# A change to a kernel

A Trainium2 kernel in raw Bass. Each change is traced through the code before it is run; then its result is given, and at the end why.

## The inputs

From the reference program:

~~~python
kernel_name = 'mk_xattn_seq_d4_seqx_r8_91b437'
~~~

The reference program's inputs, by name, type and shape:

~~~text
x: float32 [32, 64, 128]
ctx_1024: float32 [32, 64, 128]
mask_SxS2_ik0: int32 [64, 64]
mask_Bx1x1xS2_if1: int32 [32, 1, 1, 64]
mask_Bx1xSxS2_ff0: float32 [32, 1, 64, 64]
L0_xattn_Wq: float32 [128, 128]
L0_xattn_bq: float32 [128]
L0_xattn_Wk: float32 [128, 128]
L0_xattn_bk: float32 [128]
L0_xattn_Wv: float32 [128, 128]
L0_xattn_bv: float32 [128]
L0_xattn_Wo: float32 [128, 128]
L0_xattn_bo: float32 [128]
L0_xattn_ln_gamma: float32 [128]
L0_xattn_ln_beta: float32 [128]
L1_xattn_self_wq: float32 [128, 128]
L1_xattn_self_bq: float32 [128]
L1_xattn_self_wk: float32 [128, 128]
L1_xattn_self_bk: float32 [128]
L1_xattn_self_wv: float32 [128, 128]
L1_xattn_self_bv: float32 [128]
L1_xattn_self_wo: float32 [128, 128]
L1_xattn_self_bo: float32 [128]
L1_xattn_cross_wq: float32 [128, 128]
L1_xattn_cross_bq: float32 [128]
L1_xattn_cross_wk: float32 [128, 128]
L1_xattn_cross_bk: float32 [128]
L1_xattn_cross_wv: float32 [128, 128]
L1_xattn_cross_bv: float32 [128]
L1_xattn_cross_wo: float32 [128, 128]
L1_xattn_cross_bo: float32 [128]
L1_xattn_ff_w1: float32 [128, 512]
L1_xattn_ff_b1: float32 [512]
L1_xattn_ff_w2: float32 [512, 128]
L1_xattn_ff_b2: float32 [128]
L1_xattn_n1_g: float32 [128]
L1_xattn_n1_b: float32 [128]
L1_xattn_n2_g: float32 [128]
L1_xattn_n2_b: float32 [128]
L1_xattn_n3_g: float32 [128]
L1_xattn_n3_b: float32 [128]
L2_xattn_Wt: float32 [128, 128]
L2_xattn_bt: float32 [128]
L2_xattn_Wv: float32 [128, 128]
L2_xattn_bv: float32 [128]
L2_xattn_Wg: float32 [128, 256]
L2_xattn_bg: float32 [128]
L2_xattn_gamma: float32 [128]
L2_xattn_beta: float32 [128]
L3_xattn_ln1_w: float32 [128]
L3_xattn_ln2_w: float32 [128]
L3_xattn_Wq: float32 [128, 1024]
L3_xattn_Wk: float32 [128, 256]
L3_xattn_Wv: float32 [128, 256]
L3_xattn_Wo: float32 [1024, 128]
L3_xattn_Wgate: float32 [128, 512]
L3_xattn_Wup: float32 [128, 512]
L3_xattn_Wdown: float32 [512, 128]
~~~

## The kernel

This version passes the check below. Parts that the changes do not touch are left out, as marked.

~~~python
from contextlib import ExitStack
import numpy as np
import concourse.bass as bass
from concourse import mybir
F32 = mybir.dt.float32
BF16 = mybir.dt.bfloat16
I32 = mybir.dt.int32
ALU = mybir.AluOpType
ACT = mybir.ActivationFunctionType
AX = mybir.AxisListType
B, S, D = 32, 64, 128
H, DH = 16, 8
GB = 4
GT = GB * S
NG = B // GB
NT = B * S // 128
TG = GT // 128
NPH = 3
NP = H // 2
FF = 512
FT = FF // 128
NKV, HD3 = 4, 64
NQ3 = H // 2
MASKED = -float(2 ** 60)
LN_EPS, RMS_EPS, Q_EPS = 1e-5, 1e-6, 1e-5
SC8 = float(DH) ** -0.5
CV = {n: i for i, n in enumerate(
    ["g0", "b0"] + [f"{k}{p}" for p in range(NPH) for k in ("bq", "bk", "bv")] + [f"b1_{i}" for i in range(FT)]
    + ["bt", "bvis", "bg", "ln1", "ln2"] + [f"hm{c}" for c in range(4)])}
RV = {n: i for i, n in enumerate(["bo0", "bo1", "bo2", "b2", "g1", "be1", "g2", "be2", "g3", "be3", "g4", "be4"])}
C_ID, C_E2, C_E1, C_SA, C_SB, C_S2, C_ROPEQ, C_COS, C_SIN, C_END = 0, 128, 256, 384, 512, 640, 768, 896, 960, 1024
NSEL = 6
NK3 = NKV * HD3
RG = 4
VIS = 8
WARM = 9
S_BANK, PT_BANK, A_BANK, N_BANK, SUM_BANK = (0, 1, 2, 3), (4, 5), 6, 7, 5
UP_BANK, FIN_BANK, DOWN_BANK = ((1, 2), (3, 0)), 6, 5
RING3 = (7, 4, 1, 2, 3, 0, 6, 5)
def constants():
    c = np.zeros((128, C_END), np.float32)
    p = np.arange(128)
    c[p, C_ID + p] = 1.0
    for col in range(128):
        c[p % S == col % S, C_E2 + col] = 1.0
        c[(p < S) & (p % S == col % S), C_E1 + col] = 1.0
        c[p % 32 == col % S, C_SA + col] = 1.0
        c[p % 32 == col % S - 32, C_SB + col] = 1.0
        c[p % 32 == col // S, C_S2 + col] = 1.0
    inv = (np.float32(1.0) / np.float32(10000.0) ** (np.arange(0, HD3, 2, dtype=np.float32) / np.float32(HD3)))
    ang = np.arange(S, dtype=np.float32)[:, None] * inv[None, :].astype(np.float32)
    ang = np.concatenate([ang, ang], -1)
    cos, sin = np.cos(ang).T.astype(np.float32), np.sin(ang).T.astype(np.float32)
    sin = np.concatenate([-sin[:HD3 // 2], sin[HD3 // 2:]], 0)
    c[:, C_ROPEQ:C_ROPEQ + 2 * S] = np.tile(np.concatenate([cos, -sin], 1), (2, 1)) * np.float32(HD3 ** -0.5)
    c[:, C_COS:C_COS + HD3] = np.concatenate([cos.T, cos.T], 0)
    c[:, C_SIN:C_SIN + HD3] = np.concatenate([sin.T, sin.T], 0)
    return c
def build(nc, dr, out):
    with ExitStack() as ctx:
        def sb(name, shape, dt=F32):
            return ctx.enter_context(nc.sbuf_tensor(name, shape, dt))
        def sem(name):
            return ctx.enter_context(nc.semaphore(name))
        x_all = sb("x_all", [128, NT, D])
        wide = sb("wide", [128, 2 * GB * H * S])
        q3x = sb("q3x", [128, 2048])
        k3 = wide[:, 4096:6144].rearrange("p (g c a k) -> p g c a k", g=2, c=2, a=2)
        kcs = wide[:, 6144:6656].rearrange("p (t n) -> p t n", t=TG)
        xn_all = wide[:, 0:NT * D].rearrange("p (n d) -> p n d", d=D)
        ctx_t = wide[:, 2048:4096]
        r_op = wide[:, 4096:6144].rearrange("p (a c k) -> p a c k", a=2, c=4)
        k_t = wide[:, 6144:6656].rearrange("p (a k) -> p a k", a=2)
        blocks = sb("blocks", [128, 3584])
        v3 = blocks[:, 0:1024].rearrange("p (g t n) -> p g t n", g=2, t=TG)
        v_bd = blocks[:, 0:3072].rearrange("p (a b d) -> p a b d", a=3, b=GB * NP)
        q3 = [[t.rearrange("p (c m q) -> p c m q", c=2, m=4) for t in half]
              for half in ((wide[:, 0:2048], wide[:, 2048:4096]), (blocks[:, 1024:3072], q3x[:, :]))]
        q_t = blocks[:, 3072:3584].rearrange("p (a q) -> p a q", a=2)
        late = sb("late", [128, 2 * 8 * GT])
        a3_t = late[:, :].rearrange("p (a n q) -> p a n q", a=2, n=8)
        m3 = late[:, 0:B * S].rearrange("p (b k) -> p b k", b=B)
        mcross = late[:, B * S:B * S + NT * S].bitcast(I32).rearrange("p (n k) -> p n k", k=S)
        ctx_tok = sb("ctx_tok", [128, NT, D])
        cst = sb("cst", [128, C_END])
        cv = sb("cv", [128, len(CV)])
        rv = sb("rv", [128, len(RV), D])
        idb = sb("idb", [128, NSEL, 128], BF16)
        ones = sb("ones", [128, 128])
        wa = sb("wa", [128, NPH, 4, 128])
        w1 = sb("w1", [128, FF])
        w2 = sb("w2", [128, FT, D])
        wl2 = sb("wl2", [128, 4, D])
        wq3 = sb("wq3", [128, NQ3, 128])
        wk3 = sb("wk3", [128, NK3])
        wv3 = sb("wv3", [128, NKV * HD3])
        wo3 = sb("wo3", [128, 8, D])
        wg3 = sb("wg3", [128, 2, FF])
        wd3 = sb("wd3", [128, FT, D])
        mself = sb("mself", [128, 2, S], I32)
        bself = sb("bself", [128, 2, S], BF16)
        bcross = sb("bcross", [128, NT, S], BF16)
        m3a = sb("m3a", [128, B, S], BF16)
        m3b = sb("m3b", [128, B, S], BF16)
        neghalf = sb("neghalf", [128, 64])
        qs = sb("qs", [128, 4])
        qg = sb("qg", [128, 4, 4])
        in_t = sb("in_t", [128, 2, GT])
        negm = sb("negm", [128, 4, NP], BF16)
        probs = sb("probs", [128, 2, 512])
        probs_t = sb("probs_t", [128, 2, 512])
        o_t = sb("o_t", [128, 2, 4 * 128])
        rden = sb("rden", [128, 2, 16, 2])
        a_tok = sb("a_tok", [128, 2, TG, 128])
        a_t = sb("a_t", [128, 2, GT])
        resb = sb("resb", [128, 2, TG, D])
        y = sb("y", [128, 2, TG, D])
        yg = sb("yg", [128, 2, TG, D])
        st = sb("st", [128, 2, TG, 6])
        mv = sb("mv", [128, 2, TG, 2])
        veps = sb("veps", [128, 2, TG])
        rstd = sb("rstd", [128, 2, TG])
        shared = sb("shared", [128, 4096])
        pt = shared[:, :].rearrange("p (a r n) -> p a r n", a=2, r=RG)
        h_t = shared[:, 0:2048].rearrange("p (a i q) -> p a i q", a=2, i=FT)
        p3 = sb("p3", [128, 3, 512])
        vpool = sb("vpool", [128, B])
        vmean = sb("vmean", [128, B])
        vp = sb("vp", [128, B])
        gv = sb("gv", [128, B])
        tp_t = sb("tp_t", [128, 2, GT])
        agm = sb("agm", [128, 2, GB])
        agm2 = sb("agm2", [128, 2, GB])
        ex = sb("ex", [128, 2, GB, S])
        exs = sb("exs", [128, 2, GB])
        exr = sb("exr", [128, 2, GB])
        gvr = sb("gvr", [128, 2, GB])
        vpr = sb("vpr", [128, 2, GB])
        gp = sb("gp", [128, 2, GT])
        gate = sb("gate", [128, 2, GT])
        wvis = sb("wvis", [128, 2, GT])
        fus = sb("fus", [128, 2, GT])
        fused = wide[:, 7168:7680].rearrange("p (a n) -> p a n", a=2)
        yn2 = wide[:, 7680:8192].rearrange("p (a t d) -> p a t d", a=2, t=TG)
        xl_t = a_t
        st2 = sb("st2", [128, 2, TG, 6])
        mv2 = sb("mv2", [128, 2, TG, 2])
        veps2 = sb("veps2", [128, 2, TG])
        rstd2 = sb("rstd2", [128, 2, TG])
        agp = o_t
        vph = sb("vph", [128, B])
        bgh = sb("bgh", [128, 1])
        sq = sb("sq", [128, 2, D])
        ss3 = sb("ss3", [128, 2, 4])
        ms3 = sb("ms3", [128, 2, 4])
        rs3 = sb("rs3", [128, 2, 4])
        hn = shared[:, 2048:3072].rearrange("p (a i d) -> p a i d", a=2, i=4)
        hn_t = shared[:, 3072:4096].rearrange("p (a n) -> p a n", a=2)
        kc = sb("kc", [128, TG, NK3])
        ks = wa[:, :, :, :].rearrange("p a b c -> p (a b c)")[:, FT * GT:FT * GT + TG * NK3]\
            .rearrange("p (t n) -> p t n", t=TG)
        mx3 = sb("mx3", [128, 3, NP])
        sm3 = sb("sm3", [128, 3, NP])
        rc3 = sb("rc3", [128, 3, NP])
        h3 = wa[:, :, :, :].rearrange("p a b c -> p (a b c)")[:, 0:FT * GT].rearrange("p (n q) -> p n q", n=FT)
        th = (w1[:, :], w2[:, :, :].rearrange("p a b -> p (a b)"))
        hm_t = in_t
        hm = a_tok
        sqm = y[:, 0, :, :]
        ssm = sb("ssm", [128, 2, TG])
        msm = sb("msm", [128, 2, TG])
        rsm = sb("rsm", [128, 2, TG])
        ps = ctx.enter_context(nc.psum_tensor("ps", [128, 8, 512], F32))
        ident = cst[:, C_ID:C_ID + 128]
        N, QSUM = ps[:, N_BANK, :], ps[:, SUM_BANK, :]
        def a_bank(w):
            return ps[:, N_BANK if w == 1 else A_BANK, :]
        def col(name):
            i = CV[name]
            return cv[:, i:i + 1]
        head_masks = cv[:, CV["hm0"]:CV["hm0"] + 4]
        def row(name, n=TG):
            return rv[:, RV[name], :].unsqueeze(1).to_broadcast([128, n, D])
        names = """ld_x0 ld_x ld_small ld_cst ld_rv ld_w0 ld_wa ld_ctx0 ld_ctx ld_w ld_m ld_w3 cst_bf quant q_sum q_abs q_gam q_gc ones_set pz
            ln0_mv ln0_ve ln0_r ln0 m_bias m3_split
            pe_in act_in pe_qk act_q dve_k pool_k pe_v dve_v pe_s dve_max pe_sm act_exp pe_pt act_pt pe_pv act_ot
            pe_ot dve_rc dve_atok pe_at act_at pe_o pool_res dve_y dve_st dve_mv dve_ve pool_r pool_yn pool_yg pool_x
            f_in f_ine f_h f_g f_o f_y f_st f_mv f_ve f_r f_yn f_x f_res
            v_sum v_mean v_pe v_evac v_half g_max g_max2 g_exp g_er g_sc g_gm g_gp g_sig g_w g_fm g_f
            g_st g_mv g_ve g_r g_yn g_yg g_x
            h_sq h_ms h_r h_n p_use d_use a_use d_kr d_ks s3 s3m s3x s3e s3s s3r s3n t3 t3e pv3 pv3e
            m_sq m_ms m_r m_n m_th st_out""".split()
        sm = {n: sem(n) for n in names}
        block = ctx.enter_context(nc.Block())
        HALVES = (
            (("s0", 0), ("s1", 0), ("pv0", -1), ("pv1", -1), ("l_in", 2), ("md", -2), ("l_text", 2), ("out", -1),
             ("l_gate", 2), ("t0", 0), ("in", 1), ("t1", 0), ("k", 1), ("q0", 1), ("q1", 1)),
            (("s0", 0), ("s1", 0), ("pv0", -1), ("pv1", -1), ("m_in", -1), ("kt", 1), ("ks", 1), ("q2", 1), ("q3", 1),
             ("out", -1), ("v", 1), ("mg0", -1), ("mu0", -1), ("l_back", 2), ("t0", 0), ("mg1", -1), ("mu1", -1), ("t1", 0)),
        )
        OPENING = (
            (("s0", 0), ("s1", 0), ("l_back", 1), ("l_in", 2), ("l_text", 2), ("l_gate", 2), ("t0", 0), ("t1", 0)),
            (("s0", 0), ("s1", 0), ("pv0", -1), ("pv1", -1), ("in", 1), ("out", -1), ("k", 1), ("q0", 1), ("q1", 1),
             ("l_back", 2), ("kt", 1), ("ks", 1), ("q2", 1), ("q3", 1), ("v", 1), ("t0", 0), ("t1", 0)),
        )
        ENDING = (
            (("pv0", -1), ("pv1", -1), ("out", -1), ("md", -2)),
            (("s0", 0), ("s1", 0), ("pv0", -1), ("pv1", -1), ("m_in", -1), ("out", -1), ("mg0", -1), ("mu0", -1),
             ("mg1", -1), ("mu1", -1), ("t0", 0), ("t1", 0)),
        )
        ROUNDS = range(NG + 2)
        EARLY_A = {3: ("l_text", 0), 4: ("l_in", 1), 5: ("l_gate", 1)}
        EARLY_B = {2: ("l_in", 0), 3: ("l_gate", 0), 4: ("l_text", 1), 5: ("l_back", 0)}
        EARLY = [part[g] for g in range(NG + 1) for part in (EARLY_A, EARLY_B) if g in part]
        RAMP = (("in", 0), ("k", 0), ("q0", 0), ("q1", 0), ("kt", 0), ("ks", 0), ("q2", 0), ("q3", 0), ("v", 0))
        PER_UNIT = {"s0": "s3x", "s1": "s3x", "t0": "t3e", "t1": "t3e", "pv0": "pv3e", "pv1": "pv3e"}
        UNITS = (*PER_UNIT, "out")
        BY_ACT = ("in", "l_in", "l_text", "l_gate", "l_back", "kt", "ks", "v", "m_in")
        def half(r, h):
            steps = (OPENING if r == 0 else ENDING if (r, h) >= (NG - 1, 1) else HALVES)[h]
            uses = [(what, 2 * r + h + d if what in UNITS else r + d) for what, d in steps]
            return [(what, i) for what, i in uses if 0 <= i < (2 * NG if what in UNITS else NG)]
        order = [*EARLY, *RAMP, *(use for r in ROUNDS for h in range(2) for use in half(r, h))]
        NEARLY = len(EARLY)
        slot = {use: n for n, use in enumerate(order)}
        def filled(what, g):
            return sum(w not in PER_UNIT for w, _ in order[:slot[what, g] + 1])
        def ring_bank(n):
            return (4, 7)[n % 2] if n < NEARLY else RING3[(n - NEARLY) % len(RING3)]
        def before(n):
            return max((m for m in range(n) if ring_bank(m) == ring_bank(n)), default=None)
        def bank_of(what, i):
            return ps[:, ring_bank(slot[what, i]), :]
        def released(what, i):
            if what in PER_UNIT:
                return sm[PER_UNIT[what]], 2 * i + int(what[-1]) + 1
            mine = what in BY_ACT
            return (sm["a_use" if mine else "d_use"],
                    sum(w not in PER_UNIT and (w in BY_ACT) == mine for w, _ in order[:slot[what, i] + 1]))
        NW = NPH * NG
        NU = NW * RG
        def v_slot(t, b2, m):
            return (b2 * TG + t) * NP + m
        RING = [use for w in range(NW + 2)
                for use in (("p", w - 1, 3), ("f", w - 2, 0), ("p", w, 0), ("p", w, 1), ("p", w, 2))
                if 0 <= use[1] < NW]
        RING_AT = {use: n for n, use in enumerate(RING)}
        def ring_of(*use):
            return ps[:, PT_BANK[RING_AT[use] % 2], :]
        def ring_released(*use):
            kind, w, r = RING[RING_AT[use] - 2]
            if kind == "p":
                return sm["act_pt"], RG * w + r + 1
            return sm["act_at"], w + 1
        OT = ps[:, S_BANK[0], :]
        @block.sync
        def _(eng):
            x_v = dr["x_tok"].rearrange("(n p) d -> p n d", p=128)
            wa_v = wa[:, :, :, :].rearrange("p a b c -> p (a b c)")
            eng.dma_start(wa_v[:, 0:4 * 128], dr["wa"][:, 0:4 * 128]).then_inc(sm["ld_w0"], 16)
            eng.dma_start(x_all[:, 0:2 * TG, :], x_v[:, 0:2 * TG, :]).then_inc(sm["ld_x0"], 16)
            eng.dma_start(ctx_t[:, 0:2 * GT], dr["ctx_t"][:, 0:2 * GT]).then_inc(sm["ld_ctx0"], 16)
            eng.dma_start(x_all[:, 2 * TG:NT, :], x_v[:, 2 * TG:NT, :]).then_inc(sm["ld_x"], 16)
            eng.dma_start(ctx_t[:, 2 * GT:], dr["ctx_t"][:, 2 * GT:]).then_inc(sm["ld_ctx"], 16)
            eng.dma_start(wa_v[:, 4 * 128:], dr["wa"][:, 4 * 128:]).then_inc(sm["ld_wa"], 16)
            eng.wait_ge(sm["pz"], 2)
            for r in range(RG):
                eng.dma_start(mself[32 * r:32 * r + 32, :, :], dr["mask_self"].rearrange("(s r) k -> r s k", s=2))\
                   .then_inc(sm["ld_m"], 16)
                eng.dma_start(mcross[32 * r:32 * r + 2, :, :], dr["mask_cross"].rearrange("(n b) k -> b n k", b=2))\
                   .then_inc(sm["ld_m"], 16)
            eng.dma_start(w1[:, :], dr["w1"]).then_inc(sm["ld_w"], 16)
            eng.dma_start(w2[:, :, :], dr["w2"].rearrange("(t p) n -> p t n", p=128)).then_inc(sm["ld_w"], 16)
            eng.dma_start(wl2[:, :, :].rearrange("p a b -> p (a b)"), dr["wl2"]).then_inc(sm["ld_w"], 16)
            m3_src = dr["mask_l3"].rearrange("b q k -> q b k")
            for half in range(2):
                eng.dma_start(m3[half * S:(half + 1) * S, :, :], m3_src).then_inc(sm["ld_w3"], 16)
            eng.dma_start(ctx_tok[:, :, :], dr["ctx_tok"].rearrange("(n p) d -> p n d", p=128)).then_inc(sm["ld_w3"], 16)
            for t, n in ((wq3[:, :, :].rearrange("p a b -> p (a b)"), "wq3"),
                         (wk3[:, :], "wk3"),
                         (wv3[:, :], "wv3"), (wo3[:, :, :].rearrange("p a b -> p (a b)"), "wo3"),
                         (wg3[:, :, :].rearrange("p a b -> p (a b)"), "wg3"),
                         (wd3[:, :, :].rearrange("p a b -> p (a b)"), "wd3")):
                eng.dma_start(t, dr[n]).then_inc(sm["ld_w3"], 16)
            o_v = out.rearrange("(n p) d -> p n d", p=128)
            for g in range(NG):
                eng.wait_ge(*released("md", g))
                eng.dma_start(o_v[:, TG * g:TG * g + TG, :], x_all[:, TG * g:TG * g + TG, :])\
                   .then_inc(sm["st_out"], 16)
            eng.wait_ge(sm["st_out"], 16 * NG)
        LD_W3 = 16 * 9
        M3_SPLIT = 5 * (B // 4)
        LD_M = 16 * 2 * RG
        @block.tensor
        def _(pe):
            mm = nc.tensor.matmul
            pe.wait_ge(sm["ones_set"], 1)
            pe.wait_ge(sm["q_abs"], 1)
            mm(QSUM[:, 0:4], ones[:, :], qs[:, :], start=True, stop=True).then_inc(sm["q_sum"], 1)
            for i in range(WARM):
                mm(ps[:, S_BANK[i % 4], 0:128], ones[:, :], ones[:, :], start=True, stop=True)
            pe.wait_ge(sm["ld_small"], 32)
            pe.wait_ge(sm["cst_bf"], 1)
            def transposes_in(w):
                ph, g = divmod(w, NG)
                if ph == 0:
                    pe.wait_ge(sm["ln0"], g + 1)
                elif ph == 1:
                    pe.wait_ge(sm["dve_y"], g + 1)
                else:
                    pe.wait_ge(sm["pool_x"], g + 1)
                if w >= 2:
                    pe.wait_ge(sm["dve_v"], 1 if w == 2 else w)
                src = xn_all if ph == 0 else x_all
                for t in range(TG):
                    ins = nc.tensor.transpose(a_bank(w)[:, t * 128:t * 128 + 128], src[:, TG * g + t, :], ident)
                ins.then_inc(sm["pe_in"], 1)
            def kv_src(w):
                ph, g = divmod(w, NG)
                return in_t[:, w % 2, :] if ph == 1 else ctx_t[:, g * GT:g * GT + GT]
            def project_qk(w):
                ph = w // NG
                pe.wait_ge(sm["act_in"], w + 1)
                if w == 0:
                    pe.wait_ge(sm["quant"], 2)
                    pe.wait_ge(sm["ld_ctx0"], 16)
                elif w == 2:
                    pe.wait_ge(sm["ld_ctx"], 16)
                elif w == NG:
                    pe.wait_ge(sm["ld_wa"], 16)
                mm(a_bank(w)[:, 0:GT], wa[:, ph, 0, :], in_t[:, w % 2, :], start=True, stop=True)
                mm(a_bank(w)[:, GT:2 * GT], wa[:, ph, 1, :], kv_src(w), start=True, stop=True).then_inc(sm["pe_qk"], 1)
            def project_v(w):
                ph = w // NG
                pe.wait_ge(sm["act_q"], w + 1)
                if w == 0:
                    pe.wait_ge(sm["quant"], 3)
                for t in range(TG):
                    ins = mm(a_bank(w)[:, t * 128:t * 128 + 128], kv_src(w)[:, t * 128:t * 128 + 128], wa[:, ph, 2, :],
                             start=True, stop=True)
                ins.then_inc(sm["pe_v"], 1)
            def scores(w):
                ph, g = divmod(w, NG)
                pe.wait_ge(sm["act_q"], w + 1)
                pe.wait_ge(sm["pool_k"], w + 1)
                if w >= 1:
                    pe.wait_ge(sm["act_exp"], RG * w)
                if w >= 2:
                    pe.wait_ge(sm["dve_atok"], w - 1)
                if w == NG:
                    pe.wait_ge(sm["m_bias"], 1)
                    pe.wait_ge(sm["cst_bf"], 2)
                rows = [slice(32 * r, 32 * r + 32) for r in range(RG)]
                if ph == 1:
                    for s in range(2):
                        for r in range(RG):
                            mm(ps[:, S_BANK[r], :], idb[rows[r], 3 + s, :],
# ... lines 358 to 373 left out
            def subtract_max(w, r):
                n = RG * w + r
                pe.wait_ge(sm["dve_max"], n + 1)
                mm(ps[:, S_BANK[r], :], idb[:, 0, :], negm[:, n % 4, :].unsqueeze(2).to_broadcast([128, NP, S]),
                   start=False, stop=True, skip_group_check=True).then_inc(sm["pe_sm"], 1)
# ... lines 379 to 402 left out
            def out_tokens(w):
                pe.wait_ge(sm["act_ot"], w + 1)
                if w + 1 < NW:
                    pe.wait_ge(sm["act_exp"], RG * (w + 1) + 1)
                for n in range(4):
                    ins = nc.tensor.transpose(OT[:, n * 128:n * 128 + 128], o_t[:, w % 2, n * 128:n * 128 + 128], ident)
                ins.then_inc(sm["pe_ot"], 1)
            def out_features(w):
                pe.wait_ge(sm["dve_atok"], w + 1)
                pe.wait_ge(*ring_released("f", w, 0))
                bank = ring_of("f", w, 0)
                for t in range(TG):
                    ins = nc.tensor.transpose(bank[:, t * 128:t * 128 + 128], a_tok[:, w % 2, t, :], ident)
                ins.then_inc(sm["pe_at"], 1)
# ... lines 417 to 432 left out
            def pooled_visual(i):
                pe.wait_ge(sm["ld_w"], 48)
                if i == 0:
                    pe.wait_ge(sm["v_mean"], 1)
                else:
                    pe.wait_ge(sm["v_evac"], 1)
                mm(ps[:, S_BANK[1], 0:B], wl2[:, 1 + 2 * i, :], (vmean, vp)[i][:, :], start=True, stop=True)\
                    .then_inc(sm["v_pe"], 1)
# ... lines 441 to 520 left out
            def part_in(what, g):
# ... lines 522 to 524 left out
                elif what == "m_in":
                    pe.wait_ge(sm["m_n"], g + 1)
                    src = [hm[:, g % 2, i, :] for i in range(TG)]
                elif what in ("kt", "ks"):
# ... lines 529 to 543 left out
            def part_q(g, i):
                for j in range(2):
                    ins = mm(bank_of(f"q{i}", g)[:, j * GT:j * GT + GT], wq3[:, 2 * i + j, :], hn_t[:, g % 2, 0:GT],
                             start=True, stop=True, skip_group_check=True)
                return ins
            def part_kv(what, g):
                if what == "k":
                    pe.wait_ge(*released("in", g))
                for i in range(TG):
                    ins = mm(bank_of(what, g)[:, i * NK3:i * NK3 + NK3], hn_t[:, g % 2, GT + i * 128:GT + i * 128 + 128],
                             (wk3 if what == "k" else wv3)[:, :], start=True, stop=True, skip_group_check=True)
                return ins
            def part_out(n):
                g, u = divmod(n, TG)
                pe.wait_ge(sm["pv3e"], 2 * (n + 1))
                for i in range(8):
                    ins = mm(bank_of("out", n)[:, 0:128], a3_t[:, g % 2, i, u * 128:u * 128 + 128],
                             wo3[:, i, :], start=(i == 0), stop=(i == 7), skip_group_check=True)
                return ins
            def part_text(g):
                pe.wait_ge(*released("l_in", g))
                return mm(bank_of("l_text", g)[:, 0:GT], wl2[:, 0, :], xl_t[:, g % 2, :], start=True, stop=True)
            def part_gate(g):
                pe.wait_ge(*released("l_text", g))
                bank = bank_of("l_gate", g)
                for b in range(GB):
                    n = g * GB + b
                    mm(bank[:, GT + b * S:GT + b * S + S], vp[:, n:n + 1].to_broadcast([128, 128]),
                       tp_t[:, g % 2, b * S:b * S + S], start=True, stop=True, skip_group_check=True)
                return mm(bank[:, 0:GT], wl2[:, 2, :], tp_t[:, g % 2, :], start=True, stop=True, skip_group_check=True)
            def part_gate_up(g, j, i):
                if (j, i) == (0, 0):
                    pe.wait_ge(*released("m_in", g))
                for c in range(2):
                    f = 2 * i + c
                    ins = mm(bank_of(("mg", "mu")[j] + str(i), g)[:, c * GT:c * GT + GT], wg3[:, j, f * 128:f * 128 + 128],
                             hm_t[:, g % 2, :], start=True, stop=True, skip_group_check=True)
                return ins
            def part_down(g):
                pe.wait_ge(*released("mu1", g))
                for t in range(TG):
                    for i in range(FT):
                        ins = mm(bank_of("md", g)[:, t * 128:t * 128 + 128], h3[:, i, t * 128:t * 128 + 128], wd3[:, i, :],
                                 start=(i == 0), stop=(i == FT - 1), skip_group_check=True)
                return ins
# ... lines 589 to 649 left out
            def transpose3(t):
                take_bank(f"t{t % 2}", t // 2)
                pe.wait_ge(sm["s3n"], t + 1)
                bank = bank_of(f"t{t % 2}", t // 2)
                for c in range(4):
                    ins = nc.tensor.transpose(bank[:, c * 128:c * 128 + 128], probs[:, t % 2, c * 128:c * 128 + 128], ident)
                ins.then_inc(sm["t3"], 1)
# ... lines 657 to 698 left out
        def _(act):
            A_ = nc.scalar.activation
# ... lines 701 to 708 left out
            def cast_selectors():
                act.wait_ge(sm["ld_cst"], 16)
                A_(idb[:, 1:, :].rearrange("p a b -> p (a b)"), cst[:, 128:128 * NSEL], ACT.Copy).then_inc(sm["cst_bf"], 1)
            def evac_in(w):
                ph = w // NG
                act.wait_ge(sm["pe_in"], w + 1)
                if ph == 0:
                    ins = A_(in_t[:, w % 2, :], a_bank(w)[:, 0:GT], ACT.Identity, bias=col("b0"), scale=col("g0"))
                else:
                    ins = A_(in_t[:, w % 2, :], a_bank(w)[:, 0:GT], ACT.Copy)
                ins.then_inc(sm["act_in"], 1)
            def evac_q(w):
                act.wait_ge(sm["dve_k"], w + 1)
                if w >= 2:
                    act.wait_ge(sm["pe_s"], w - 1)
                A_(q_t[:, w % 2, :], a_bank(w)[:, 0:GT], ACT.Identity, bias=col(f"bq{w // NG}")).then_inc(sm["act_q"], 1)
            def exps(w, r):
                n = RG * w + r
                act.wait_ge(sm["pe_sm"], n + 1)
                if n >= 3:
                    act.wait_ge(sm["pe_pt"], n - 2)
                A_(p3[:, n % 3, :], ps[:, S_BANK[r], :], ACT.Exp, scale=SC8).then_inc(sm["act_exp"], 1)
            def evac_pt(w, r):
                act.wait_ge(sm["pe_pt"], RG * w + r + 1)
                if w >= 2:
                    act.wait_ge(sm["pe_pv"], w - 1)
                A_(pt[:, w % 2, r, :], ring_of("p", w, r), ACT.Copy).then_inc(sm["act_pt"], 1)
            def evac_ot(w):
                act.wait_ge(sm["pe_pv"], w + 1)
                if w >= 2:
                    act.wait_ge(sm["pe_ot"], w - 1)
                A_(o_t[:, w % 2, :], N, ACT.Copy).then_inc(sm["act_ot"], 1)
            def evac_at(w):
                act.wait_ge(sm["pe_at"], w + 1)
                if w >= 2:
                    act.wait_ge(sm["pe_o"], w - 1)
                A_(a_t[:, w % 2, :], ring_of("f", w, 0)[:, 0:GT], ACT.Identity, bias=col(f"bv{w // NG}"))\
                    .then_inc(sm["act_at"], 1)
# ... lines 747 to 750 left out
            def vis_mean():
                act.wait_ge(sm["v_sum"], 1)
                A_(vmean[:, :], vpool[:, :], ACT.Copy, scale=1.0 / S).then_inc(sm["v_mean"], 1)
            def vis_out(i):
                act.wait_ge(sm["v_pe"], i + 1)
                if i == 0:
                    ins = A_(vp[:, :], ps[:, S_BANK[1], 0:B], ACT.Identity, bias=col("bvis"))
                else:
                    ins = A_(gv[:, :], ps[:, S_BANK[1], 0:B], ACT.Copy)
                ins.then_inc(sm["v_evac"], 1)
            def f_in(g):
                act.wait_ge(sm["f_in"], g + 1)
                A_(in_t[:, g % 2, :], ps[:, FIN_BANK, 0:GT], ACT.Copy).then_inc(sm["f_ine"], 1)
# ... lines 764 to 817 left out
            def l2_tanh(g):
                act.wait_ge(sm["g_gp"], g + 1)
                act.wait_ge(sm["v_half"], 1)
                if g >= 2:
                    act.wait_ge(sm["g_w"], g - 1)
                A_(gate[:, g % 2, :], gp[:, g % 2, :], ACT.Tanh, bias=bgh[:, :], scale=0.5).then_inc(sm["g_sig"], 1)
            def sq3(g):
# ... lines 825 to 827 left out
                for i in range(4):
# ... lines 829 to 832 left out
                    A_(sq[:, i % 2, :], src, ACT.Square, accum_out=ss3[:, g % 2, i:i + 1]).then_inc(sm["h_sq"], 1)
            def m_sq(g):
                act.wait_ge(*released("out", TG * g + 1))
                if g >= 2:
                    act.wait_ge(sm["m_n"], g - 1)
                for i in range(TG):
                    n = TG * g + i
                    if n >= 2:
                        act.wait_ge(sm["m_sq"], n - 1)
                    A_(sqm[:, i % 2, :], x_all[:, n, :], ACT.Square, accum_out=ssm[:, g % 2, i:i + 1]).then_inc(sm["m_sq"], 1)
            def rms(g):
                gs = g % 2
# ... lines 845 to 851 left out
            def m_rms(g):
                act.wait_ge(sm["m_r"], g + 1)
                if g >= 2:
                    act.wait_ge(sm["p_use"], filled("m_in", g - 2))
                for i in range(TG):
                    ins = A_(hm[:, g % 2, i, :], x_all[:, TG * g + i, :], ACT.Copy, scale=rsm[:, g % 2, i:i + 1])
                ins.then_inc(sm["m_n"], 1)
            def read(what, g):
                bank = bank_of(what, g)
                gs = g % 2
                act.wait_ge(sm["p_use"], filled(what, g))
                if what == "in":
                    ins = A_(hn_t[:, gs, :], bank, ACT.Copy, scale=col("ln1"))
                elif what == "m_in":
                    ins = A_(hm_t[:, gs, :], bank[:, 0:GT], ACT.Copy, scale=col("ln2"))
                elif what == "l_in":
                    if g >= 2:
                        act.wait_ge(sm["g_f"], g - 1)
                    ins = A_(xl_t[:, gs, :], bank[:, 0:GT], ACT.Copy)
                elif what == "l_text":
                    ins = A_(tp_t[:, gs, :], bank[:, 0:GT], ACT.Identity, bias=col("bt"))
                elif what == "l_gate":
                    if g >= 2:
                        act.wait_ge(sm["g_gp"], g - 1)
                    ins = A_(agp[:, gs, :], bank, ACT.Copy)
                elif what == "l_back":
                    if g >= 2:
                        act.wait_ge(sm["g_yn"], g - 1)
                    ins = A_(fused[:, gs, :], bank[:, 0:GT], ACT.Copy)
                elif what in ("kt", "ks"):
                    ins = A_(k3[:, gs, ("kt", "ks").index(what), :, :].rearrange("p a k -> p (a k)"), bank, ACT.Copy)
                else:
                    ins = A_(v3[:, gs, :, :].rearrange("p t n -> p (t n)"), bank, ACT.Copy)
                ins.then_inc(sm["a_use"], 1)
            def m_tanh(g, i):
                act.wait_ge(sm["p_use"], filled(f"mg{i}", g))
                A_(th[i], bank_of(f"mg{i}", g), ACT.Tanh, scale=0.5).then_inc(sm["m_th"], 1)
            def exps3(t):
                act.wait_ge(sm["s3x"], t + 1)
                A_(p3[:, t % 3, :], p3[:, t % 3, :], ACT.Exp).then_inc(sm["s3e"], 1)
            def evac_t3(t):
                act.wait_ge(sm["t3"], t + 1)
                if t >= 2:
                    act.wait_ge(sm["pv3"], t // 2)
                A_(probs_t[:, t % 2, :], bank_of(f"t{t % 2}", t // 2), ACT.Copy).then_inc(sm["t3e"], 1)
            def evac_pv3(t):
                g, u = divmod(t, GB)
                act.wait_ge(sm["pv3"], t // 2 + 1)
                if g >= 2 and u == 0:
                    act.wait_ge(sm["p_use"], filled("out", TG * (g - 2) + 1))
                A_(a3_t[:, g % 2, :, u * S:u * S + S], bank_of(f"pv{t % 2}", t // 2).rearrange("p (a q) -> p a q", q=S), ACT.Copy)\
                    .then_inc(sm["pv3e"], 1)
            def opening():
                read("l_back", 1)
                exps3(0)
                read("l_in", 2)
                exps3(1)
                read("l_text", 2)
                read("l_gate", 2)
                evac_t3(0)
                evac_t3(1)
                sq3(1)
                l2_exp(2)
                rms(1)
                evac_pv3(0)
                evac_pv3(1)
                read("in", 1)
                exps3(2)
                exps3(3)
                l2_tanh(2)
                read("l_back", 2)
                read("kt", 1)
                read("ks", 1)
                read("v", 1)
                evac_t3(2)
            def first_half(r):
                n = 2 * r
                live, older = r < NG, 0 <= n - 1 < 2 * NG
                if older:
                    evac_t3(2 * n - 1)
                if 1 <= r < NG - 1:
                    sq3(r + 1)
                if older:
                    evac_pv3(2 * n - 2)
                    evac_pv3(2 * n - 1)
                if live:
                    exps3(2 * n)
                if r + 2 < NG:
                    read("l_in", r + 2)
                if live:
                    exps3(2 * n + 1)
                if r + 1 < NG:
                    rms(r + 1)
                if r + 2 < NG:
                    read("l_text", r + 2)
                if 0 <= r - 1 < NG:
                    m_sq(r - 1)
                if r + 2 < NG:
                    read("l_gate", r + 2)
                if live:
                    evac_t3(2 * n)
                if r + 1 < NG:
                    read("in", r + 1)
                if r + 2 < NG:
                    l2_exp(r + 2)
                if live:
                    evac_t3(2 * n + 1)
                if 0 <= r - 1 < NG:
                    m_rms(r - 1)
            def second_half(r):
                n = 2 * r + 1
                live = r < NG
                if live:
                    evac_pv3(2 * n - 2)
                    evac_pv3(2 * n - 1)
                if 0 <= r - 1 < NG:
                    read("m_in", r - 1)
                if r + 2 < NG:
                    l2_tanh(r + 2)
                if live:
                    exps3(2 * n)
                if r + 1 < NG:
                    read("kt", r + 1)
                if live:
                    exps3(2 * n + 1)
                if r + 1 < NG:
                    read("ks", r + 1)
                    read("v", r + 1)
                if 0 <= r - 1 < NG:
                    m_tanh(r - 1, 0)
                if r + 2 < NG:
                    read("l_back", r + 2)
                if r < NG - 1:
                    evac_t3(2 * n)
                if 0 <= r - 1 < NG:
                    m_tanh(r - 1, 1)
                if r == NG - 1:
                    evac_t3(2 * n)
            for g in range(2, NG):
                if g == 4:
                    read("l_in", 1)
                    f_in(5)
                gelu(g)
                if g == 3:
                    read("l_text", 0)
                if g == 4:
                    read("l_text", 1)
                    l2_tanh(0)
                if g == 5:
                    read("l_gate", 1)
                if g + 1 < NG and g != 4:
                    f_in(g + 1)
                if g == 2:
                    read("l_in", 0)
                if g == 3:
                    read("l_gate", 0)
                    l2_exp(0)
                if g == 5:
                    read("l_back", 0)
                if g == 6:
                    sq3(0)
            rms(0)
            for what, g in RAMP:
                if what in BY_ACT:
                    read(what, g)
                if what == "in":
                    l2_exp(1)
                    l2_tanh(1)
            opening()
            for r in ROUNDS[1:]:
                first_half(r)
                second_half(r)
        @block.vector
        def _(dve):
            V = nc.vector
            V.memset(ones[:, :], 1.0).then_inc(sm["ones_set"], 1)
            dve.wait_ge(sm["ld_w0"], 16)
            V.tensor_reduce(qs[:, :], wa[:, 0, :, :], AX.X, ALU.add, apply_absolute_value=True).then_inc(sm["q_abs"], 1)
            dve.wait_ge(sm["q_sum"], 1)
            def ln0(g):
                dve.wait_ge(sm["ld_x" if g >= 2 else "ld_x0"], 16)
                if g >= 2:
                    dve.wait_ge(sm["ln0"], g - 1)
                for t in range(TG):
                    V.bn_stats(st[:, g % 2, t, :], x_all[:, TG * g + t, :]).then_inc(sm["ln0_mv"], 1)
                for t in range(TG):
                    dve.wait_ge(sm["ln0_mv"], 4 * g + 1 + t)
                    V.bn_aggr(mv[:, g % 2, t, :], st[:, g % 2, t, :]).then_inc(sm["ln0_mv"], 1)
                dve.wait_ge(sm["ln0_mv"], 4 * g + 4)
                V.tensor_scalar(veps[:, g % 2, :], mv[:, g % 2, :, 1], LN_EPS, None, ALU.add).then_inc(sm["ln0_ve"], 1)
            def scales():
                dve.wait_ge(sm["q_sum"], 1)
                n = 0
                for args in ((qg[:, 0, :], QSUM[:, 0:4], 1.0 / (D * D), None, ALU.mult),
                             (qg[:, 1, :], qg[:, 0, :], Q_EPS, None, ALU.add),
                             (qg[:, 2, :], qg[:, 1, :], 0.5, None, ALU.mult),
                             (qg[:, 3, :], qg[:, 1, :], -0.5, None, ALU.mult)):
                    V.tensor_scalar(*args).then_inc(sm["q_gam"], 1)
                    n += 1
                    dve.wait_ge(sm["q_gam"], n)
            def quantise(i):
                c = slice(i * 128, i * 128 + 128)
                pos, neg, w = probs_t[:, 0, c], probs_t[:, 1, c], wa[:, 0, i, :]
                V.tensor_scalar(pos, w, qg[:, 2, i:i + 1], qg[:, 0, i:i + 1], ALU.is_gt, ALU.mult)
                V.tensor_scalar(neg, w, qg[:, 3, i:i + 1], qg[:, 0, i:i + 1], ALU.is_lt, ALU.mult).then_inc(sm["q_gc"], 1)
                dve.wait_ge(sm["q_gc"], 3 * i + 1)
                V.tensor_tensor(pos, pos, neg, ALU.subtract).then_inc(sm["q_gc"], 1)
                dve.wait_ge(sm["q_gc"], 3 * i + 2)
                V.tensor_tensor(pos, pos, w, ALU.subtract).then_inc(sm["q_gc"], 1)
                dve.wait_ge(sm["q_gc"], 3 * i + 3)
                V.tensor_tensor(w, w, pos, ALU.add).then_inc(sm["quant"], 1)
            def norm0(g):
                dve.wait_ge(sm["ln0_r"], g + 1)
                for t in range(TG):
                    ins = V.tensor_scalar(xn_all[:, TG * g + t, :], x_all[:, TG * g + t, :], mv[:, g % 2, t, 0:1],
                                          rstd[:, g % 2, t:t + 1], ALU.subtract, ALU.mult)
                ins.then_inc(sm["ln0"], 1)
            def halves():
                dve.wait_ge(sm["v_evac"], 2)
                V.tensor_scalar(vph[:, :], vp[:, :], 0.5, None, ALU.mult)
                V.tensor_scalar(bgh[:, :], col("bg"), 0.5, None, ALU.mult).then_inc(sm["v_half"], 1)
            def masks():
                dve.wait_ge(sm["ld_m"], LD_M)
                dve.wait_ge(sm["ld_cst"], 16)
                V.tensor_scalar(bself[:, :, :], mself[:, :, :], 0.0, MASKED, ALU.is_equal, ALU.mult)
                V.tensor_scalar(bcross[:, :, :], mcross[:, :, :], 0.0, MASKED, ALU.is_equal, ALU.mult).then_inc(sm["m_bias"], 1)
            def evac_k(w):
                dve.wait_ge(sm["pe_qk"], w + 1)
                if w >= 2:
                    dve.wait_ge(sm["pool_k"], w - 1)
                V.tensor_scalar(k_t[:, w % 2, :], a_bank(w)[:, GT:2 * GT], col(f"bk{w // NG}"), None, ALU.add)\
                    .then_inc(sm["dve_k"], 1)
            def evac_v(w):
                dve.wait_ge(sm["pe_v"], w + 1)
                if w == 0:
                    dve.wait_ge(sm["pz"], 5)
                if w >= 3:
                    dve.wait_ge(sm["pe_pv"], w - 2)
                for j in range(2):
                    for b2 in range(2):
                        src = a_bank(w)[b2 * S:b2 * S + S, 0:GT].rearrange("p (m j d) -> p j m d", j=2, d=DH)[:, j]
                        dst = v_bd[j * S:j * S + S, w % 3, b2 * 16:b2 * 16 + 16, j * DH:j * DH + DH]
                        ins = V.tensor_copy(dst, src)
                ins.then_inc(sm["dve_v"], 1)
            def smax(w, r):
                n = RG * w + r
                dve.wait_ge(sm["pe_s"], w + 1)
                if n >= 4:
                    dve.wait_ge(sm["pe_sm"], n - 3)
                V.tensor_reduce(negm[:, n % 4, :], ps[:, S_BANK[r], :].rearrange("p (a k) -> p a k", k=S), AX.X,
                                ALU.max, negate=True).then_inc(sm["dve_max"], 1)
            def norm_tok(w):
                ws = w % 2
                dve.wait_ge(sm["pe_ot"], w + 1)
                b4 = OT.rearrange("p (m c) -> p m c", c=32)
                V.reciprocal(rden[:, ws, :, :], b4[:, :, 16:18]).then_inc(sm["dve_rc"], 1)
                dve.wait_ge(sm["dve_rc"], w + 1)
                if w >= 2:
                    dve.wait_ge(sm["pe_at"], w - 1)
                V.tensor_tensor(a_tok[:, ws, :, :].rearrange("p t (m j d) -> p (t m) j d", j=2, d=DH),
                                b4[:, :, 0:16].rearrange("p m (j d) -> p m j d", d=DH),
                                rden[:, ws, :, :].unsqueeze(3).to_broadcast([128, 16, 2, DH]), ALU.mult)\
                    .then_inc(sm["dve_atok"], 1)
            def layer_norm(src, n, s, gs, st=st, mv=mv, veps=veps):
                for t in range(TG):
                    V.bn_stats(st[:, gs, t, :], src(t)).then_inc(sm[s + "st"], 1)
                for t in range(TG):
                    dve.wait_ge(sm[s + "st"], TG * n + t + 1)
                    V.bn_aggr(mv[:, gs, t, :], st[:, gs, t, :]).then_inc(sm[s + "mv"], 1)
                dve.wait_ge(sm[s + "mv"], TG * n + TG)
                V.tensor_scalar(veps[:, gs, :], mv[:, gs, :, 1], LN_EPS, None, ALU.add).then_inc(sm[s + "ve"], 1)
            def residual(w):
                ph, g = divmod(w, NG)
                ws = w % 2
                dve.wait_ge(sm["pe_o"], w + 1)
                dve.wait_ge(sm["pool_res"], w + 1)
                src = N[:, 0:GT].rearrange("p (t d) -> p t d", d=D)
                if ph == 0:
                    V.tensor_tensor(x_all[:, TG * g:TG * g + TG, :], src, resb[:, ws, :, :], ALU.add)\
                        .then_inc(sm["dve_y"], 1)
                    return
                n = w - NG
                if n >= 2:
                    dve.wait_ge(sm["pool_x"], n - 1)
                V.tensor_tensor(y[:, ws, :, :], src, resb[:, ws, :, :], ALU.add).then_inc(sm["dve_y"], 1)
            def residual_norm(w):
                dve.wait_ge(sm["dve_y"], w + 1)
                layer_norm(lambda t: y[:, w % 2, t, :], w - NG, "dve_", w % 2)
            def pass_rows(w):
                n = w - NG
                ph, g = divmod(w, NG)
                gs = w % 2
                dve.wait_ge(sm["pool_r"], n + 1)
                dve.wait_ge(sm["pool_x"], n - 1)
                for t in range(TG):
                    ins = V.scalar_tensor_tensor(yg[:, gs, t, :], y[:, gs, t, :], mv[:, gs, t, 0:1], rv[:, RV[f"g{ph}"], :],
                                                 ALU.subtract, ALU.mult)
                ins.then_inc(sm["pool_yn"], 1)
                dve.wait_ge(sm["pool_yn"], n + 1)
                for t in range(TG):
                    V.scalar_tensor_tensor(x_all[:, TG * g + t, :], yg[:, gs, t, :], rstd[:, gs, t:t + 1],
                                           rv[:, RV[f"be{ph}"], :], ALU.mult, ALU.add).then_inc(sm[("pool_yg", "pool_x")[t]], 1)
            def ffn_sum(g):
                gs = g % 2
                dve.wait_ge(sm["f_o"], g + 1)
                dve.wait_ge(sm["f_res"], g + 1)
                if g >= 2:
                    dve.wait_ge(sm["f_x"], g - 1)
                else:
                    dve.wait_ge(sm["pool_x"], 2 * NG - 1 + g)
                V.tensor_tensor(y[:, gs, :, :], ps[:, DOWN_BANK, 0:GT].rearrange("p (t d) -> p t d", d=D),
                                resb[:, gs, :, :], ALU.add).then_inc(sm["f_y"], 1)
                dve.wait_ge(sm["f_y"], g + 1)
                layer_norm(lambda t: y[:, gs, t, :], g, "f_", gs)
            def ffn_rows(g):
                gs = g % 2
                dve.wait_ge(sm["f_r"], g + 1)
                for t in range(TG):
                    ins = V.scalar_tensor_tensor(yg[:, gs, t, :], y[:, gs, t, :], mv[:, gs, t, 0:1], rv[:, RV["g3"], :],
                                                 ALU.subtract, ALU.mult)
                ins.then_inc(sm["f_yn"], 1)
                dve.wait_ge(sm["f_yn"], g + 1)
                for t in range(TG):
                    ins = V.scalar_tensor_tensor(x_all[:, TG * g + t, :], yg[:, gs, t, :], rstd[:, gs, t:t + 1],
                                                 rv[:, RV["be3"], :], ALU.mult, ALU.add)
                ins.then_inc(sm["f_x"], 1)
            ln0(0)
            scales()
            quantise(0)
            quantise(1)
            ln0(1)
            quantise(2)
            norm0(1)
            dve.wait_ge(sm["ld_small"], 32)
            evac_k(0)
            evac_k(1)
            ln0(2)
            for w in range(NW + 2):
                now, last, older = w < NW, 0 <= w - 1 < NW, 0 <= w - 2 < NW
                if now:
                    for i in range(RG):
                        smax(w, i)
# ... lines 1194 to 1222 left out
            NL = 2 * NG
            def l2_max(g):
                gs = g % 2
                dve.wait_ge(*released("l_gate", g))
                V.tensor_reduce(agm[:, gs, :], agp[:, gs, GT:2 * GT].rearrange("p (b k) -> p b k", k=S), AX.X, ALU.max)\
                    .then_inc(sm["g_max"], 1)
                dve.wait_ge(sm["g_max"], g + 1)
                V.tensor_scalar(agm2[:, gs, :], agm[:, gs, :], -2.0, None, ALU.mult).then_inc(sm["g_max2"], 1)
# ... lines 1231 to 1240 left out
            def l2_weigh(g):
                gs = g % 2
                dve.wait_ge(sm["g_sig"], g + 1)
                V.scalar_tensor_tensor(wvis[:, gs, :], gate[:, gs, :], 1.0, ex[:, gs, :, :].rearrange("p b k -> p (b k)"),
                                       ALU.add, ALU.mult).then_inc(sm["g_w"], 1)
            def l2_stats(g):
                dve.wait_ge(*released("l_back", g))
                layer_norm(lambda t: fused[:, g % 2, t * 128:t * 128 + 128], g, "g_", g % 2, st2, mv2, veps2)
# ... lines 1249 to 1268 left out
            def rms_mean(g):
                dve.wait_ge(sm["h_sq"], 4 * g + 4)
                V.tensor_scalar(ms3[:, g % 2, :], ss3[:, g % 2, :], 1.0 / D, RMS_EPS, ALU.mult, ALU.add)\
                    .then_inc(sm["h_ms"], 1)
            def m_rms_mean(g):
                dve.wait_ge(sm["m_sq"], TG * g + TG)
                V.tensor_scalar(msm[:, g % 2, :], ssm[:, g % 2, :], 1.0 / D, RMS_EPS, ALU.mult, ALU.add)\
                    .then_inc(sm["m_ms"], 1)
            def read_q(g, i):
                if g >= 2 and i == 0:
# ... lines 1279 to 1297 left out
            def read_out(n):
                return V.tensor_tensor(x_all[:, n, :], bank_of("out", n)[:, 0:128], x_all[:, n, :], ALU.add)
            def read_x(what, g):
                xs = x_all[:, TG * g:TG * g + TG, :]
                return V.tensor_tensor(xs, bank_of(what, g)[:, 0:GT].rearrange("p (t d) -> p t d", d=D), xs, ALU.add)
            def read_gate(g, i):
                dve.wait_ge(sm["m_th"], 2 * g + i + 1)
                return V.scalar_tensor_tensor(th[i], th[i], 1.0, bank_of(f"mg{i}", g), ALU.add, ALU.mult)
            def read_up(g, i):
                dve.wait_ge(*released(f"mg{i}", g))
                return V.scalar_tensor_tensor(h3[:, 2 * i:2 * i + 2, :].rearrange("p n q -> p (n q)"), th[i], 0.5,
                                              bank_of(f"mu{i}", g), ALU.mult, ALU.mult)
# ... lines 1310 to 1334 left out
            def sum3(t):
                dve.wait_ge(sm["s3e"], t + 1)
                V.tensor_reduce(sm3[:, t % 3, :], p3[:, t % 3, :].rearrange("p (a k) -> p a k", k=S), AX.X, ALU.add)\
                    .then_inc(sm["s3s"], 1)
                dve.wait_ge(sm["s3s"], t + 1)
                V.reciprocal(rc3[:, t % 3, :], sm3[:, t % 3, :]).then_inc(sm["s3r"], 1)
# ... lines 1341 to 1446 left out
        def _(pool):
            P = nc.gpsimd
            def rsqrt(dst, src, n, done):
                P.tensor_tensor(dst, src, neghalf[:, 0:n], ALU.pow).then_inc(done, 1)
# ... lines 1451 to 1494 left out
            def affine(ve, r, yn_s, yg_s, x_s, n, g, gs, gamma, beta):
                pool.wait_ge(ve, n + 1)
                rsqrt(rstd[:, gs, :], veps[:, gs, :], TG, r)
                pool.wait_ge(r, n + 1)
                for t in range(TG):
                    ins = P.tensor_scalar(yg[:, gs, t, :], y[:, gs, t, :], mv[:, gs, t, 0:1], rstd[:, gs, t:t + 1],
                                          ALU.subtract, ALU.mult)
                ins.then_inc(yn_s, 1)
                scale_shift(yn_s, yg_s, x_s, n, g, gs, gamma, beta, yg, yg)
            def scale_shift(done_yn, yg_s, x_s, n, g, gs, gamma, beta, yn, yg):
                pool.wait_ge(done_yn, n + 1)
                P.tensor_tensor(yg[:, gs, :, :], yn[:, gs, :, :], row(gamma), ALU.mult).then_inc(yg_s, 1)
                pool.wait_ge(yg_s, n + 1)
                P.tensor_tensor(x_all[:, TG * g:TG * g + TG, :], yg[:, gs, :, :], row(beta), ALU.add).then_inc(x_s, 1)
            def mask_k(w):
                pool.wait_ge(sm["dve_k"], w + 1)
                if w >= 2:
                    pool.wait_ge(sm["pe_s"], w - 1)
                P.tensor_tensor(r_op[:, w % 2, :, :], k_t[:, w % 2, :].unsqueeze(1).to_broadcast([128, 4, GT]),
                                head_masks.unsqueeze(2).to_broadcast([128, 4, GT]), ALU.mult).then_inc(sm["pool_k"], 1)
# ... lines 1515 to 1521 left out
            def affine_of(w):
                ph, g = divmod(w, NG)
                affine(sm["dve_ve"], sm["pool_r"], sm["pool_yn"], sm["pool_yg"], sm["pool_x"], w - NG, g, w % 2,
                       f"g{ph}", f"be{ph}")
            def f_res(g):
                pool.wait_ge(sm["pool_x"], NG + g + 1)
                if g < 2:
                    pool.wait_ge(sm["dve_y"], NW - 1 + g)
                else:
                    pool.wait_ge(sm["f_y"], g - 1)
                P.tensor_tensor(resb[:, g % 2, :, :], x_all[:, TG * g:TG * g + TG, :], row("b2"), ALU.add)\
                    .then_inc(sm["f_res"], 1)
# ... lines 1534 to 1547 left out
            def pass_rstd(w):
                pool.wait_ge(sm["dve_ve"], w - NG + 1)
                rsqrt(rstd[:, w % 2, :], veps[:, w % 2, :], TG, sm["pool_r"])
                f_res(w - (NW - 2))
# ... lines 1552 to 1563 left out
                def swapped(a, j):
                    return a.rearrange("p t (n d) -> p (t n) d", d=HD3)[:, :, (1 - j) * half:(2 - j) * half]
# ... lines 1566 to 1590 left out
            def l2_rstd(g):
                pool.wait_ge(sm["g_ve"], g + 1)
                rsqrt(rstd2[:, g % 2, :], veps2[:, g % 2, :], TG, sm["g_r"])
            def l2_affine(g):
                scale_shift(sm["g_yn"], sm["g_yg"], sm["g_x"], g, g, g % 2, "g4", "be4", yn2, yn2)
            def rms_power(g):
                pool.wait_ge(sm["h_ms"], g + 1)
                rsqrt(rs3[:, g % 2, :], ms3[:, g % 2, :], 4, sm["h_r"])
            def m_rms_power(g):
                pool.wait_ge(sm["m_ms"], g + 1)
                rsqrt(rsm[:, g % 2, :], msm[:, g % 2, :], TG, sm["m_r"])
            def opening():
                l2_rstd(1)
# ... lines 1604 to 1625 left out
            def second_half(r):
                if r + 2 < NG:
                    l2_fuse(r + 2)
                if r < NG:
                    probs3(4 * r + 2)
                    probs3(4 * r + 3)
# ... lines 1632 to 1655 left out
_OUT = (B, S, D)
def kernel(**inputs):
    import concourse.bacc as bacc
    from concourse.bass_utils import run_bass_kernel_spmd as run
    def i(name):
        return np.asarray(inputs[name])
    def pairs(a):
        return a.reshape(D, 2, 2, 4, HD3).transpose(0, 1, 3, 2, 4).reshape(D, NQ3, 2 * HD3)
    def p_first(a, t):
        return a.reshape(t, 128, -1).transpose(1, 0, 2).reshape(128, -1)
# ... lines 1666 to 1694 left out
    dram = {n: nc.dram_tensor("in_" + n, a.shape, mybir.dt.from_np(a.dtype), kind="ExternalInput").ap()
            for n, a in arrays.items()}
    out = nc.dram_tensor("result", (B * S, D), F32, kind="ExternalOutput").ap()
# ... lines 1698 to 1701 left out
~~~

## The check

Each version is built for the chip and then run in the instruction-level simulator with its race detector on. The run must end, and the outputs must be finite and agree with the reference within bounds. A version can fail by a data race, a semaphore race, a deadlock, NaN or inf, wrong values, a read of memory that it has not written, or a refusal by the build. The simulator fills memory that was never written with NaN and refuses most reads of bytes that still belong to an earlier tile.

## Change 1, to the kernel above

~~~diff
--- before.py
+++ after.py
@@ -1025,6 +1025,10 @@
         def _(dve):
             V = nc.vector
             V.memset(ones[:, :], 1.0).then_inc(sm["ones_set"], 1)
+            V.memset(yg[:, :, :, :], 0.0).then_inc(sm["f_yn"], 1)
+            dve.wait_ge(sm["f_yn"], 1)
+            V.transpose(y[:, 0, 0, :], yg[:, 0, 0, :])
+            V.stream_shuffle(y[:, 1, 0, :], yg[:, 0, 0, :], [i ^ 1 for i in range(32)])
             dve.wait_ge(sm["ld_w0"], 16)
             V.tensor_reduce(qs[:, :], wa[:, 0, :, :], AX.X, ALU.add, apply_absolute_value=True).then_inc(sm["q_abs"], 1)
             dve.wait_ge(sm["q_sum"], 1)
~~~

### Trace

1. The diff has one hunk, at the head of the vector block, after the `ones` memset.
 - Line a: `V.memset(yg[:, :, :, :], 0.0).then_inc(sm["f_yn"], 1)` writes all of `yg` (128 x 2 x 2 x 128 fp32) and raises `f_yn` by 1.
 - Line b: `dve.wait_ge(sm["f_yn"], 1)`.
 - Line c: `V.transpose(y[:, 0, 0, :], yg[:, 0, 0, :])` reads `yg` half 0 and writes `y` half 0, token tile 0; it carries no increment.
 - Line d: `V.stream_shuffle(y[:, 1, 0, :], yg[:, 0, 0, :], [i ^ 1 for i in range(32)])` reads the same `yg` slice and writes `y` half 1, tile 0; it carries no increment.

2. Operands. All are fp32 in SBUF on partitions 0 to 127, and in and out are both [128,128]. The Trainium skill's VectorE page gives the transpose as 32x32 blocks staying in SBUF, so the shape divides evenly. The shuffle list has 32 entries, a permutation within 32. Each instruction has one SBUF input starting at quadrant 0, so the two-quadrant hang does not arise. `yg` and `y` already exist, so no space grows.

3. Are lines c and d fed? Line a writes every byte of `yg`, and `f_yn` is 0 until line a completes, so line b holds c and d back until the zeros have landed. Lines c and d write disjoint halves of `y`. That closes the first read.

4. Do the zeros in `y` or `yg` disturb the result? `y` is next written in phase 1 by `residual`: `V.tensor_tensor(y[:, ws, :, :], ..., ALU.add).then_inc(sm["dve_y"], 1)`, and `yg` by `pass_rows` or the pool's `affine`, behind `dve_ve`. Between these and the new lines stand hundreds of VectorE instructions with completion waits, such as `dve.wait_ge(sm["q_gam"], n)`, on a strictly FIFO engine. The pool side is reached only through `dve_ve`, raised by a much later VectorE instruction. As values, the zeros are overwritten.

5. What of the semaphore? `f_yn` belongs to the FFN rows. In `ffn_rows(g)` two `scalar_tensor_tensor` instructions write `yg[:, gs, t, :]`, the last one doing `ins.then_inc(sm["f_yn"], 1)`. Then comes `dve.wait_ge(sm["f_yn"], g + 1)`, and the next two read `yg[:, gs, t, :]` and write `x_all`. Does any printed line compensate for the added 1? The waits still say `g + 1`, and no clear of `f_yn` is printed.

6. Counts by hand, assuming one increment per group as printed.
 - g = 0: before the change, `f_yn` is 0, the increment makes 1, and the wait for 1 sees group 0's write. After it, `f_yn` is already 1 from line a, so the wait for 1 passes while both `yg` writes may be in flight.
 - g = 3: line a plus groups 0 to 2 gives 4, and the wait asks for 4; it passes on group 2's increment.
 - g = 7 (last, NG = 8): line a plus groups 0 to 6 gives 8, and the wait asks for 8. It is again one group early.

7. Is there another order between the write and the read? The instructions are adjacent: write t=0, write t=1 (increment), a wait already met, read t=0, read t=1. For t=0 one VectorE instruction sits between its write and its read. For t=1 the only instruction between is the read for t=0, and that one carries no wait. The Trainium skill's VectorE page says that the drain after an operation does not make a same-engine read-after-write safe and that a semaphore is needed. It measures one intervening operation as enough for the stale values in its cases, but that is an observation, not an ordering. The semaphore was the only ordering edge, and it is gone.

8. Could this instead be a semaphore race? Line a's increment and the groups' increments all come from VectorE, in its FIFO order, and line a is already awaited by line b. The value reaching each wait is therefore determinate but too low a bar. The fault falls on `yg` memory. A deadlock cannot follow from an extra increment under `wait_ge`. Further increments of `f_yn` may stand in left-out lines; they cannot restore this wait.

9. Weighing. The new transposes are fed and legal. The certain fault is that `ffn_rows` reads `yg` behind a wait that the memset has already satisfied, from g = 0 onwards and on every schedule. The forecast is an unordered write and read of `yg`, reported as a data race. A semaphore complaint or wrong values rank behind it.

Verdict before the run: it fails with a data race (chance of passing: 4 in 100).

### Result

The version failed with a data race.

~~~text
RaceCondition: Single-core race (core 0)
READ(yg) without proper synchronization with prior op WRITE(yg) which is DVE instruction #455, but this READ is only synchronized with DVE instructions through #453.
Prior Instruction I-7995 : DVE TensorScalarPtr wait:S[f_r]>=1 out=[dt.float32@yg_set:[[512, 128], [1, 128]]] in=[dt.float32@y_set:[[512, 128], [1, 128]], dt.float32@mv_set:[[8, 128], [1, 1]], dt.float32@rv_set+1024:[[1536, 128], [1, 128]]] op0=AluOpType.subtract reverse0=False op1=AluOpType.mult reverse1=False apply_transpose=False is_tensor_scalar_addr=False is_scalar_tensor_tensor=True is_tensor_tensor_scan=False negate_second_output=False 
Current Instruction I-7998 : DVE TensorScalarPtr wait:S[f_yn]>=1 out=[dt.float32@x_all_set:[[2048, 128], [1, 128]]] in=[dt.float32@yg_set:[[512, 128], [1, 128]], dt.float32@rstd_set:[[4, 128], [1, 1]], dt.float32@rv_set+1152:[[1536, 128], [1, 128]]] op0=AluOpType.mult reverse0=False op1=AluOpType.add reverse1=False apply_transpose=False is_tensor_scalar_addr=False is_scalar_tensor_tensor=True is_tensor_tensor_scan=False negate_second_output=False 
~~~

## Trying a fix

Steps 5 to 7 hold. The WRITE is DVE instruction #455, I-7995, the g = 0, t = 0 write of `yg` with `g3` (`rv_set+1024`). The READ is I-7998, behind `S[f_yn]>=1`, which the added memset alone meets, so its ordering reaches only #453. The start-up handshake needs a count of its own.

~~~diff
--- before.py
+++ after.py
@@ -190,5 +190,5 @@
             g_st g_mv g_ve g_r g_yn g_yg g_x
             h_sq h_ms h_r h_n p_use d_use a_use d_kr d_ks s3 s3m s3x s3e s3s s3r s3n t3 t3e pv3 pv3e
-            m_sq m_ms m_r m_n m_th st_out""".split()
+            m_sq m_ms m_r m_n m_th st_out yg_zero""".split()
         sm = {n: sem(n) for n in names}
         block = ctx.enter_context(nc.Block())
@@ -1026,6 +1026,6 @@
             V = nc.vector
             V.memset(ones[:, :], 1.0).then_inc(sm["ones_set"], 1)
-            V.memset(yg[:, :, :, :], 0.0).then_inc(sm["f_yn"], 1)
-            dve.wait_ge(sm["f_yn"], 1)
+            V.memset(yg[:, :, :, :], 0.0).then_inc(sm["yg_zero"], 1)
+            dve.wait_ge(sm["yg_zero"], 1)
             V.transpose(y[:, 0, 0, :], yg[:, 0, 0, :])
             V.stream_shuffle(y[:, 1, 0, :], yg[:, 0, 0, :], [i ^ 1 for i in range(32)])
~~~

With `yg_zero` for the memset, `f_yn` starts the FFN at 0 and `g + 1` again names group g's own write, for all eight groups. The transpose and shuffle still wait for the zeros. The list grows from 119 to 120 semaphores, below the 256 on the core, of which some are reserved. The run had already passed the start-up and the middle phases, so a fault hidden behind I-7998 is the remaining risk, and a small one, since later lines are those of the passing kernel. Chance of passing: 95 in 100.

The patched version passed the check.

The patched version passed in the simulator, so with `yg_zero` the memset no longer feeds the waits on `f_yn`, and no second fault showed; it was not run on a chip. The patch cures the fault: each group's wait depends on its own writes again. It keeps the memset, the wait, the transpose and the shuffle, and gives up only one more semaphore.

## Why change 1 failed

The deciding rule is the race detector's: on VectorE, a read after a write by the same engine needs a wait that covers the write, or an explicit drain, between them. Before the change, group g's last `yg` write alone brought `f_yn` to g + 1. The Trainium skill's VectorE page measured stale reads on trn2 without a semaphore, and none with one operation between. One instruction stands between each pair here, so whether a chip would return stale data is unclear.

The trace in hindsight. The trace's forecast was right, and steps 5 to 7 decided it. Their counts hold when recounted: 1 at g = 0, 4 at g = 3 and 8 at g = 7, each one group early. The failing run confirms g = 0 only; the later groups were not reached, and the patched version passed with all of them.

The message's #455 does not confirm step 4's "hundreds of VectorE instructions": it is a write in `ffn_rows`, well after the first phase 1 writes that step 4 speaks of. The printed functions suggest somewhat over two hundred before the first phase 1 write of `y`, so the word is loose, but the ordering does not rest on the number. The closing of step 4 is sound: `affine` waits on `dve_ve`, and `pass_rows` waits on `pool_r`, which `pass_rstd` raises only after its own wait on `dve_ve`.

The result settles step 8's doubt: the checker reported the memory race, not a semaphore race. Step 7 left the chip's behaviour open, and it stays open. Its remark that the read for t = 0 carries no wait is wrong in the letter: the message shows `S[f_yn]>=1` on I-7998. That wait was already met by the memset, so it orders neither write before the reads.

To carry over. When an added instruction increments an existing semaphore, find every absolute `wait_ge` on that semaphore and recount it, since one added increment that lands before such a wait can let it pass before its own producer has finished.
